# A change to a kernel

A Trainium2 kernel in Tile for eight cores. Each change is traced through the code before it is run; then its result is given, and at the end why.

## The inputs

From the reference program:

~~~python
kernel_name = 'mk_vit_tower_d1_tok_img768_r4_1944f4'
~~~

The reference program's inputs, by name, type and shape, before any split over the cores:

~~~text
x: bfloat16 [32, 3, 96, 96]
L0_tok_ln1_g: bfloat16 [768]
L0_tok_ln1_b: bfloat16 [768]
L0_tok_Wl: bfloat16 [768, 192]
L0_tok_bl: bfloat16 [192]
L0_tok_ln2_g: bfloat16 [192]
L0_tok_ln2_b: bfloat16 [192]
L0_attn_W_qkv: bfloat16 [192, 576]
L0_attn_b_qkv: bfloat16 [576]
L0_attn_W_out: bfloat16 [192, 192]
L0_attn_b_out: bfloat16 [192]
L0_ffn_w_router: bfloat16 [192, 8]
L0_ffn_wi: bfloat16 [8, 192, 768]
L0_ffn_wo: bfloat16 [8, 768, 192]
~~~

## The kernel

This version passes the check below. Parts that the changes do not touch are left out, as marked.

~~~python
import ml_dtypes
import numpy as np
from concourse import mybir
from concourse.libnrt import PhysicalAddress, get_dma_mask_from_physical, logical_to_physical_core_id
BF = mybir.dt.bfloat16
F32 = mybir.dt.float32
ACT = mybir.ActivationFunctionType
ALU = mybir.AluOpType
AX = mybir.AxisListType
EPS = 1e-5
NEG = -30000.0
def input_shard_spec():
    return {"x": (("core_a", "core_b", "hbm"), None, None, None)}
class Consts:
    def __init__(self):
        self.cols, self.at, self.n = [], {}, 0
    def add(self, name, a):
        full = np.zeros((128, a.shape[1]), np.float32)
        full[: a.shape[0]] = a
        self.at[name] = (self.n, a.shape[0], a.shape[1])
        self.n += a.shape[1]
        self.cols.append(full)
    def array(self):
        return np.concatenate(self.cols, axis=1)
def make_consts():
    c = Consts()
    c.add("ident", np.eye(128))
    a = np.zeros((100, 36))
    pos = np.zeros((100, 72))
    for i in range(2):
        for q in range(36):
            a[64 * i + q, q + 1 :] = NEG
            pos[64 * i + q, 36 * i + q] = 1
    c.add("aneg", a)
    c.add("aneg3", np.concatenate([np.tile(a, (1, 3)), np.zeros((100, 20))], axis=1))
    c.add("pos", pos)
    sel = np.zeros((24, 8, 128))
    for g in range(8):
        for j in range(3):
            sel[3 * g + j, g, 36 * j : 36 * j + 36] = -1
    c.add("sel", sel.reshape(24, 1024))
    o = np.zeros((108, 2, 128))
    for p in range(108):
        j = p // 36
        for par in range(2):
            o[p, par, 48 * par + 16 * j : 48 * par + 16 * j + 16] = 1
    c.add("oblk", o.reshape(108, 256))
    c.add("tri", np.triu(np.ones((72, 72))))
    c.add("trs", np.triu(np.ones((72, 72)), 1))
    c.add("ones", np.ones((128, 96)))
    c.add("iota", np.tile(np.repeat(np.arange(1, 46) - 64, 8), (72, 1)))
    c.add("mark", np.concatenate([-64 * np.eye(72), np.zeros((72, 56))], axis=1))
    return c
def kernel(tc, ins, outs):
    nc = tc.nc
    out = outs[0]
    C = make_consts()
    cdram = nc.inline_tensor(C.array().astype(ml_dtypes.bfloat16), "cbf")
    km = np.zeros((128, 3), np.float32)
    for p in range(112):
# ... lines 61 to 63 left out
    V, A, G, T, SP = nc.vector, nc.scalar, nc.gpsimd, nc.tensor, nc.sync
    with (
        tc.sbuf_pool(name="w", bufs=1) as wp,
        tc.psum_pool(name="ps", bufs=1) as pp,
    ):
        nbank = [0]
        def bank(i, shape, dt=F32):
            nbank[0] += 1
            return pp.tile(shape, dt, tag=f"b{i}", name=f"ps{nbank[0]}")
        def sb(shape, dt, name):
            return wp.tile(shape, dt, name=name)
        E = mybir.EngineType
        region = tc.manual_schedule(engines={E.PE, E.Activation, E.DVE, E.Pool})
        region.__enter__()
        xt = sb([112, 43, 96], BF, "xt")
        wg = sb([112, 8, 194], BF, "wg")
        fil = sb([128, 512], BF, "fil")
        selt = sb([16, 80], BF, "selt")
        V.memset(selt[:], 0.0)
        V.memset(fil[:].bitcast(F32), 0.0)
        V.memset(xt[32:64, 0:24].bitcast(F32), 0.0)
        V.memset(wg[32:64].bitcast(F32), 0.0)
        def warm(b, n, cols=512):
            f = bank(b, [128, 512])
            for _ in range(n):
                T.matmul(f[:, 0:cols], fil[:, 0:128], fil[:, 0:cols], start=True, stop=True)
        x = ins["x"]
        Wl = ins["L0_tok_Wl"]
        wl = sb([48, 16, 192], BF, "wl")
        gb = sb([16, 2, 48], BF, "gb")
        wl_src = Wl[:, :].rearrange("(p k c) e -> c p k e", c=3, k=16)
        xv = x[:, :, :, :].rearrange("b c (hp p1) w -> c p1 b hp w", p1=16)
        def ldx(eng, c, b):
            eng.dma_start(out=xt[16 * c : 16 * c + 16, 6 * b : 6 * b + 6, :], in_=xv[c, :, b])
        def ldw(eng, c):
            eng.dma_start(out=wl[16 * c : 16 * c + 16], in_=wl_src[c])
        A.preload_act_table_set("natural_log_exp_and_others")
        G.dma_start(out=gb[:, 0], in_=ins["L0_tok_ln1_g"][:].rearrange("(p k) -> p k", p=16))
        G.affine_select(
            out=selt[:],
# ... lines 104 to 109 left out
        )
        G.dma_start(out=gb[:, 1], in_=ins["L0_tok_ln1_b"][:].rearrange("(p k) -> p k", p=16))
        for c in range(3):
            ldw(SP, c)
        ldx(G, 0, 0)
        ldx(G, 1, 0)
        for c, b in ((2, 0), (2, 1), (0, 1), (2, 2), (0, 2), (0, 3), (2, 3)):
            ldx(SP, c, b)
        for c, b in ((1, 1), (1, 2), (1, 3)):
            ldx(G, c, b)
        bl = sb([1, 192], BF, "bl")
        g2 = sb([72, 192], BF, "g2")
        b2 = sb([72, 192], BF, "b2")
        G.dma_start(out=bl[:], in_=ins["L0_tok_bl"][:].rearrange("(o d) -> o d", o=1))
        cb = sb([128, C.n], BF, "cb")
        wr = sb([96, 2, 8], BF, "wr")
        cf = sb([128, 131], F32, "cf")
        wq = sb([97, 2, 576], BF, "wq")
        wo_ = sb([97, 2, 192], BF, "wout")
        SP.dma_start(out=wr[:], in_=ins["L0_ffn_w_router"][:, :].rearrange("(k p) c -> p k c", k=2))
        SP.dma_start(out=wo_[0:96], in_=ins["L0_attn_W_out"][:, :].rearrange("(k p) c -> p k c", k=2))
        SP.dma_start(out=cb[:], in_=cdram[:, :])
        SP.dma_start(out=wq[0:96], in_=ins["L0_attn_W_qkv"][:, :].rearrange("(k p) c -> p k c", k=2))
        SP.dma_start(out=cf[:], in_=fdram[:, :])
        G.dma_start(out=wo_[96:97, 1, :], in_=ins["L0_attn_b_out"][:].rearrange("(o d) -> o d", o=1))
        G.dma_start(out=g2[:], in_=ins["L0_tok_ln2_g"][:].partition_broadcast(72))
        G.dma_start(out=b2[:], in_=ins["L0_tok_ln2_b"][:].partition_broadcast(72))
        G.dma_start(out=wq[96:97, 1, :], in_=ins["L0_attn_b_qkv"][:].rearrange("(o d) -> o d", o=1))
        wia = sb([128, 8, 768], BF, "wia")
        wib = sb([128, 8, 384], BF, "wib")
        wo = sb([128, 8, 2, 3, 192], BF, "wo")
        wi_src = ins["L0_ffn_wi"]
        for e in range(0, 8, 4):
            SP.dma_start(out=wia[:, e : e + 4], in_=wi_src[e : e + 4, 0:128, :].rearrange("e p f -> p e f"))
        for k in range(2):
            SP.dma_start(
                out=wib[64 * k : 64 * k + 64],
                in_=wi_src[:, 128:192, 384 * k : 384 * k + 384].rearrange("e p f -> p e f"),
            )
        for e0, e1 in ((0, 2), (2, 5), (5, 8)):
            SP.dma_start(
                out=wo[:, e0:e1].rearrange("p e k s d -> p (e k) (s d)"),
                in_=ins["L0_ffn_wo"][e0:e1, :, :].rearrange("e (k p s) d -> p (e k) (s d)", k=2, s=3),
            )
        def K(name):
            o, r, n = C.at[name]
            return cb[0:r, o : o + n]
        ident = K("ident")
        aneg, aneg3, pos = K("aneg"), K("aneg3"), K("pos")
        sel = K("sel").rearrange("p (g m) -> p g m", g=8)
        oblk = K("oblk").rearrange("p (a b) -> p a b", a=2)
        def wide(name):
            o = C.at[name][0]
            return cb[0:72, o : o + 128]
        tri, trs, mark, o72 = wide("tri"), wide("trs"), wide("mark"), wide("ones")
        iota = K("iota").rearrange("p (c e) -> p c e", e=8)
        identf = cf[:, 0:128]
        kmask = cf[0:128, 128:131]
        eps = sb([128, 1], F32, "eps")
        V.memset(eps[:], EPS)
        on = sb([112, 96], BF, "on")
        V.memset(on[:], 1.0)
        V.memset(wg[0:48, :, 192:193], 1.0)
        V.memset(wg[64:112, :, 192:193], 1.0)
        xnT = sb([97, 2, 144], BF, "xnT")
        aT = sb([97, 2, 256], BF, "aT")
        xz = sb([97, 2, 3, 4, 128], BF, "xz")
        vblk = [sb([108, 2, 2, 2, 128], BF, f"vblk{pr}") for pr in range(2)]
        kb = [sb([128, 4, 128], BF, f"kb{hh}") for hh in range(2)]
        wqk = sb([97, 2, 2, 2, 128], BF, "wqk")
        wkm = sb([97, 2, 512], BF, "wkm")
# ... lines 181 to 183 left out
        def sm(name, shape, dt=F32):
            return wp.tile(shape, dt, name=name)
        def rstd_of(name, var_ap, shape):
            ln, r = sm(name + "l", shape), sm(name + "r", shape)
            A.activation(ln[:], var_ap, ACT.Ln, bias=eps[0:72])
            A.activation(r[:], ln[:], ACT.Exp, scale=-0.5)
            return r
        A.copy(
            xz[:].rearrange("p c j i m -> p (c j i m)").bitcast(F32).rearrange("p (a b) -> p a b", b=256),
            fil[0:97].bitcast(F32).unsqueeze(1).to_broadcast([97, 6, 256]),
        )
        V.memset(wqk[:].bitcast(F32), 0.0)
        V.memset(wkm[:].bitcast(F32), 0.0)
        V.memset(xt[:, 24:43].bitcast(F32), 0.0)
        warm(7, 5)
        gp = bank(0, [48, 16])
        gq = bank(4, [48, 16])
        gbk = gb[:].rearrange("p g (k c) -> p g k c", c=3)
        def spread(dst, which):
            for c in range(3):
                T.matmul(dst[:], selt[:, 32 - 16 * c : 80 - 16 * c], gbk[:, which, :, c], start=(c == 0), stop=(c == 2))
        gs = sb([48, 16], F32, "gs")
        b1s = sb([48, 16], BF, "b1s")
# ... lines 207 to 211 left out
        for k in range(8):
            if k == 2:
                V.tensor_copy(b1s[:], gq[:])
            for s in range(2):
# ... lines 216 to 218 left out
                if who == "V":
                    V.tensor_scalar(o, i, g, None, ALU.mult)
                else:
                    A.activation(o, i, ACT.Copy, scale=g)
        Bp, cp_ = bank(1, [72, 192]), bank(3, [72, 192])
        for k in range(16):
            T.matmul(Bp[:], b1s[:, k : k + 1].to_broadcast([48, 72]), wl[:, k], start=(k == 0), stop=False)
        for k in range(8):
            T.matmul(cp_[:], on[:, 0:72], wg[:, k, 0:192], start=(k == 0), stop=(k == 7))
        for r0, r1_ in ((0, 12), (12, 24)):
            V.tensor_copy(xt[64:112, r0:r1_, 0:88], xt[0:48, r0:r1_, 8:96])
        xw = xt[:].rearrange("p r (w k) -> p (r w) k", k=16)
        yb = [bank(i, [128, 193]) for i in (2, 6)]
        y = [b[0:72] for b in yb]
        e2 = bank(0, [72, 2])
        Br, cs = sb([72, 192], F32, "Br"), sb([72, 192], F32, "cs")
        xsq = sb([112, 72, 8], F32, "xsq")
        xs2 = sb([112, 72], BF, "xs2")
        xq1 = sb([112, 8, 72], BF, "xq1")
        A.activation(xsq[:], xw[:, 0:144:2, 0:8], ACT.Square)
        A.copy(cs[:], cp_[:])
        A.activation(xq1[:].rearrange("p k w -> p w k"), xw[:, 1:144:2, 0:8], ACT.Square)
        woc = sb([97, 2, 192], BF, "woc")
        wjk = sb([97, 2, 192], BF, "wjk")
        wnm = sb([97, 2], F32, "wnm")
        def y_of(t, ks):
            for k in ks:
                T.matmul(yb[t][:], xw[:, t:256:2, k], wg[:, k, 0:193], start=(k == 0), stop=(k == 7))
        def e2_of(t):
            if t == 0:
                T.matmul(e2[:, 0:1], xs2[:], on[:, 0:1], start=True, stop=True)
            else:
                for k in range(8):
                    T.matmul(e2[:, 1:2], xq1[:, k], on[:, 0:1], start=(k == 0), stop=(k == 7))
        def red():
            with nc.allow_low_precision("partial sums of squares feed a bf16 matmul"):
                V.tensor_reduce(xs2[:], xsq[:], AX.X, ALU.add)
        def per_t(name, shape, dt=F32):
            return [sb(shape, dt, f"{name}{t}") for t in range(2)]
        nmu, msq, var = per_t("nmu", [72, 1]), per_t("msq", [72, 1]), per_t("var", [72, 1])
        z, yy, u, h, hc = (per_t(n, [72, 192]) for n in ("z", "yy", "u", "h", "hc"))
        lnt, r1, r2, r3w = per_t("lnt", [72, 3]), per_t("r1", [72, 1]), per_t("r2", [72, 1]), per_t("r3w", [72, 96], BF)
        st2, st3 = per_t("st2", [72, 6]), per_t("st3", [72, 6])
        mv2, mv3 = per_t("mv2", [72, 2]), per_t("mv3", [72, 2])
        def nmu_of(t):
            V.tensor_scalar(nmu[t][:], y[t][:, 192:193], -1.0 / 768, None, ALU.mult)
        def msq_of(t):
            V.scalar_tensor_tensor(msq[t][:], y[t][:, 192:193], -1.0 / 768, nmu[t][:], ALU.mult, ALU.mult)
        def mom(t):
            nmu_of(t)
            msq_of(t)
        def var_of(t):
            V.scalar_tensor_tensor(var[t][:], e2[:, t : t + 1], 1.0 / 768, msq[t][:], ALU.mult, ALU.subtract)
            A.activation(lnt[t][:, 0:1], var[t][:], ACT.Ln, bias=eps[0:72])
            A.activation(r1[t][:], lnt[t][:, 0:1], ACT.Exp, scale=-0.5)
        e2s, nm2 = sm("e2s", [72, 1]), sm("nm2", [72, 1])
        def var_1():
            V.tensor_scalar(nm2[:], y[1][:, 192:193], -1.0 / 768**2, None, ALU.mult)
            nmu_of(1)
            V.scalar_tensor_tensor(var[1][:], y[1][:, 192:193], nm2[:], e2s[:], ALU.mult, ALU.add)
            A.activation(lnt[1][:, 0:1], var[1][:], ACT.Ln, bias=eps[0:72])
            A.activation(r1[1][:], lnt[1][:, 0:1], ACT.Exp, scale=-0.5)
        def z_of(t):
            V.scalar_tensor_tensor(z[t][:], cs[:], nmu[t][:], y[t][:, 0:192], ALU.mult, ALU.add)
        def yy_of(t):
            V.scalar_tensor_tensor(yy[t][:], z[t][:], r1[t][:], Br[:], ALU.mult, ALU.add)
        def ln2(t):
            V.bn_stats(st2[t][:], yy[t][:])
        def ln2b(t):
            V.bn_aggr(mv2[t][:], st2[t][:])
            A.activation(lnt[t][:, 1:2], mv2[t][:, 1:2], ACT.Ln, bias=eps[0:72])
            A.activation(r2[t][:], lnt[t][:, 1:2], ACT.Exp, scale=-0.5)
        def u_of(t):
            V.scalar_tensor_tensor(u[t][:], yy[t][:], mv2[t][:, 0:1], g2[:], ALU.subtract, ALU.mult)
        def h_of(t):
            V.scalar_tensor_tensor(h[t][:], u[t][:], r2[t][:], b2[:], ALU.mult, ALU.add)
        def ln3(t):
            V.bn_stats(st3[t][:], h[t][:])
        def hc_of(t):
            V.tensor_scalar(hc[t][:], h[t][:], mv3[t][:, 0:1], None, ALU.subtract)
        def qk_weights(kc):
            r = 96 + kc
            src = wq[0:r, kc, 288:384].rearrange("p (a j c) -> p a j c", a=2, j=3)
            for a in range(2):
                dst = wkm[0:r, kc, 64 * a : 64 * a + 432].rearrange("p (j x) -> p j x", x=144)[:, :, 0:16]
                G.tensor_copy(dst, src[:, a])
            for qk in range(2):
                src = wq[0:r, kc, 192 * qk : 192 * qk + 192].rearrange("p (h a c) -> p h a c", h=2, a=2)
                dst = wqk[0:r, kc, qk].rearrange("p h (a c) -> p h a c", a=2)[:, :, :, 0:48]
                G.tensor_copy(dst, src)
        wrs = bank(5, [96, 8])
        woT = bank(4, [96, 2, 2, 98], BF)
        wrc = sb([96, 2, 8], F32, "wrc")
        wrp = sb([96, 2, 2, 8], BF, "wrp")
        woTs = sb([96, 2, 2, 98], BF, "woTs")
        wrss = sb([96, 8], F32, "wrss")
        y_of(0, range(8))
        T.matmul(Bp[:], on[0:1, 0:72], bl[:], start=False, stop=True)
        A.copy(Br[:], Bp[:])
        red()
        mom(0)
        e2_of(0)
        var_of(0)
        z_of(0)
        for kc in range(2):
            r = 96 + kc
            A.activation(
                wjk[0:r, kc], wo_[0:r, kc], ACT.Copy, scale=-1.0 / 192, accum_out=wnm[0:r, kc : kc + 1]
            )
        y_of(1, range(4))
        e2_of(1)
        V.tensor_scalar(e2s[:], e2[:, 1:2], 1.0 / 768, None, ALU.mult)
        y_of(1, range(4, 8))
        for kc in range(2):
            T.matmul(wrs[:], on[0:96, :], wr[:, kc], start=(kc == 0), stop=(kc == 1))
        for dh in range(2):
            for kc in range(2):
                r = 96 + kc
                T.transpose(woT[:, dh, kc, 0:r], wo_[0:r, kc, 96 * dh : 96 * dh + 96], ident[0:r, 0:r])
        rawh = sb([8, 2, 72], F32, "rawh")
        rawp = sb([8, 2, 2, 128], BF, "rawp")
        G.memset(xnT[96:97, 1, :], 1.0)
        for hh in range(2):
            G.memset(aT[:, hh, 144:256].bitcast(F32), 0.0)
        G.memset(aT[96:97, 1, 0:144], 1.0)
        G.memset(rawp[:].bitcast(F32), 0.0)
        for hh in range(2):
            G.memset(kb[hh][:].bitcast(F32), 0.0)
        for pr in range(2):
            G.memset(vblk[pr][:].bitcast(F32), 0.0)
        for j in range(3):
            G.memset(xz[96:97, 1, j, :, 36 * j : 36 * j + 36], 1.0)
        yy_of(0)
        ln2(0)
        A.copy(wrss[:], wrs[:])
        var_1()
        z_of(1)
        ln2b(0)
        qk_weights(0)
        G.tensor_scalar(wrss[:], wrss[:], 1.0 / 192, None, ALU.mult)
        G.tensor_tensor(
            out=wrc[:], in0=wr[:], in1=wrss[:].unsqueeze(1).to_broadcast([96, 2, 8]), op=ALU.subtract
        )
        G.tensor_copy(wrp[:, :, 0], wrc[:])
        G.tensor_tensor(out=wrp[:, :, 1], in0=wrc[:], in1=wrp[:, :, 0], op=ALU.subtract)
        A.copy(woTs[:, :, 0, 0:96], woT[:, :, 0, 0:96])
        A.copy(woTs[:, :, 1, 0:97], woT[:, :, 1, 0:97])
        warm(7, 8)
        wrf = sb([97, 2, 2, 9], F32, "wrf")
        wor = sb([97, 2, 2, 9], BF, "wor")
        u_of(0)
        yy_of(1)
        ln2(1)
        ln2b(1)
        u_of(1)
        h_of(0)
        h_of(1)
        qk_weights(1)
        for t in range(2):
            ln3(t)
        for t in range(2):
            V.bn_aggr(mv3[t][:], st3[t][:])
        for t in range(2):
            A.activation(lnt[t][:, 2:3], mv3[t][:, 1:2], ACT.Ln, bias=eps[0:72])
        for t in range(2):
            A.activation(r3w[t][:], lnt[t][:, 2:3].to_broadcast([72, 96]), ACT.Exp, scale=-0.5)
        for t in range(2):
            hc_of(t)
        S = [[bank(((1, 2), (7, 3))[hh][par], [100, 2, 3, 36]) for par in range(2)] for hh in range(1)]
        def s_mask(hh):
            for par in range(2):
                T.matmul(
                    S[hh][par][:].rearrange("p t j k -> p (t j) k"),
                    ident[0:100, 0:100],
                    aneg.unsqueeze(1).to_broadcast([100, 6, 36]),
                    start=True,
                    stop=True,
                )
        warm(7, 3)
        opb = [bank((5, 4)[t], [128, 488]) for t in range(2)]
        for t in range(2):
            T.matmul(opb[t][:], fil[:, 0:128], fil[:, 0:488], start=True, stop=True)
        s_mask(0)
        warm(7, 1)
        htp = [bank((0, 6)[t], [96, 2, 72]) for t in range(2)]
        r3p = bank(3, [96, 2, 72])
        hT = per_t("hT", [96, 2, 72])
        op = [o[0:72, 0:192] for o in opb]
        rhp = [o[0:8, 192:264] for o in opb]
        def op_h(t):
            T.matmul(op[t], ident[0:72, 0:72], hcp[t][:, 0], start=True, stop=False, skip_group_check=True)
            T.matmul(op[t], ident[0:72, 0:72], hcp[t][:, 1], start=False, stop=True, skip_group_check=True)
        def to_T(t):
            for kc in range(2):
                T.transpose(htp[t][:, kc], hc[t][:, 96 * kc : 96 * kc + 96], identf[0:72, 0:72])
        def to_r3(t):
            T.matmul(r3p[:, t], r3w[t][:], ident[0:72, 0:72], start=True, stop=True)
        def to_xnT(t):
            V.tensor_tensor(
                out=xnT[0:96, :, t::2],
                in0=hT[t][:],
                in1=r3p[:, t].unsqueeze(1).to_broadcast([96, 2, 72]),
                op=ALU.mult,
            )
        def raw_h(t):
            for kc in range(2):
                T.matmul(rhp[t], wrc[:, kc], hT[t][:, kc], start=(kc == 0), stop=(kc == 1))
        for t in range(2):
            to_T(t)
        for t in range(2):
            A.copy(hT[t][:], htp[t][:])
        for t in range(2):
            to_r3(t)
        hcp = per_t("hcp", [72, 2, 192], BF)
        for t in range(2):
            G.tensor_copy(hcp[t][:, 0], hc[t][:])
            G.tensor_tensor(out=hcp[t][:, 1], in0=hc[t][:], in1=hcp[t][:, 0], op=ALU.subtract)
        wrr = bank(7, [97, 2, 2, 8])
        for kc in range(2):
            r = 96 + kc
            for dh in range(2):
                T.matmul(
                    wrr[0:r, kc], woTs[:, dh, kc, 0:r], wrp[:, dh], start=(dh == 0), stop=(dh == 1)
                )
        for t in range(2):
            to_xnT(t)
        A.copy(wrf[0:96, 0, :, 0:8], wrr[0:96, 0])
        A.copy(wrf[0:97, 1, :, 0:8], wrr[0:97, 1])
        raw_h(0)
        raw_h(1)
        for j in range(3):
            G.tensor_copy(
                xz[0:96, :, j, :, 36 * j : 36 * j + 36],
                xnT[0:96].rearrange("p c (i q) -> p c i q", i=4),
            )
        for kc in range(2):
            r = 96 + kc
            G.tensor_tensor(
                out=wrf[0:r, kc, 0, 0:8], in0=wrf[0:r, kc, 0, 0:8], in1=wrf[0:r, kc, 1, 0:8], op=ALU.add
            )
            G.tensor_scalar(wrf[0:r, kc, 0, 8:9], wnm[0:r, kc : kc + 1], -1.0, None, ALU.mult)
            G.tensor_copy(wor[0:r, kc, 0], wrf[0:r, kc, 0])
            G.tensor_tensor(out=wor[0:r, kc, 1], in0=wrf[0:r, kc, 0], in1=wor[0:r, kc, 0], op=ALU.subtract)
        qs = [sb([128, 144], BF, f"qs{hh}") for hh in range(2)]
        kp, kq = bank(7, [128, 144]), bank(6, [128, 3, 144])
        qp = [bank((3, 0)[hh], [128, 144]) for hh in range(2)]
        xnr = [xnT[0 : 96 + kc, kc] for kc in range(2)]
        def proj(dst, w):
            for kc in range(2):
                T.matmul(dst, w(kc, 96 + kc), xnr[kc], start=(kc == 0), stop=(kc == 1))
        proj(kp[:], lambda kc, r: wqk[0:r, kc, 1, 0])
        V.tensor_tensor(
            out=kb[0][:, :, 0:108].rearrange("p i (j k) -> p i j k", j=3),
            in0=kp[:].rearrange("p (i k) -> p i k", i=4).unsqueeze(2).to_broadcast([128, 4, 3, 36]),
            in1=kmask.unsqueeze(1).unsqueeze(3).to_broadcast([128, 4, 3, 36]),
            op=ALU.mult,
        )
        proj(qp[0][:], lambda kc, r: wqk[0:r, kc, 0, 0])
        A.copy(qs[0][:], qp[0][:])
        for j in range(3):
            proj(kq[:, j], lambda kc, r: wkm[0:r, kc, 128 * j : 128 * j + 128])
        A.activation(
            kb[1][:, :, 0:108].rearrange("p i (j k) -> p i j k", j=3),
            kq[:].rearrange("p j (i k) -> p i j k", i=4),
            ACT.Copy,
            scale=0.25,
        )
        for kc in range(2):
            r = 96 + kc
            A.activation(woc[0:r, kc], wo_[0:r, kc], ACT.Identity, bias=wnm[0:r, kc : kc + 1])
        proj(qp[1][:], lambda kc, r: wqk[0:r, kc, 0, 1])
        V.tensor_copy(qs[1][:], qp[1][:])
        mx = sb([100, 2, 2, 2, 3], BF, "mx")
        for t in range(2):
            A.copy(rawh[:, t], rhp[t])
        G.tensor_copy(rawp[:, 0, :, 0:72], rawh[:])
        G.tensor_tensor(out=rawp[:, 1, :, 0:72], in0=rawh[:], in1=rawp[:, 0, :, 0:72], op=ALU.subtract)
        def s_of(hh):
            for im in range(4):
                for par in range(2):
                    t, i, b = im // 2, im % 2, 64 * par
                    T.matmul(
                        S[hh][par][64 * i : 64 * i + 36, t],
                        qs[hh][b : b + 48, 36 * im : 36 * im + 36],
                        kb[hh][b : b + 48, im, 0:108],
                        start=False,
                        stop=True,
                        skip_group_check=True,
                    )
            for par in range(2):
                V.tensor_reduce(mx[:, par, :, hh], S[hh][par][:], AX.X, ALU.max)
        s_of(0)
        S.append([bank((7, 3)[par], [100, 2, 3, 36]) for par in range(2)])
        s_mask(1)
        s_of(1)
        st_ = [bank((0, 6)[par], [128, 2, 4, 36]) for par in range(2)]
        for par in range(2):
            T.matmul(
                st_[par][:].rearrange("p h (t i) q -> p (h t) (i q)", t=2),
                aneg3,
                pos.unsqueeze(1).to_broadcast([100, 4, 72]),
                start=True,
                stop=True,
            )
        for hh in range(2):
            for im in range(4):
                for par in range(2):
                    b = 64 * par
                    T.matmul(
                        st_[par][:, hh, im],
                        kb[hh][b : b + 48, im],
                        qs[hh][b : b + 48, 36 * im : 36 * im + 36],
                        start=False,
                        stop=True,
                        skip_group_check=True,
                    )
        vps = [bank((1, 2)[pr], [128, 2, 4, 3, 16]) for pr in range(2)]
        def v_of(im):
            for j in range(3):
                for kc in range(2):
                    r = 96 + kc
                    T.matmul(
                        vps[im // 2][:, im % 2, :, j],
                        xz[0:r, kc, j, im],
                        wq[0:r, kc, 384:576].rearrange("p (g j d) -> p g j d", g=4, j=3)[:, :, j],
                        start=(kc == 0),
                        stop=(kc == 1),
                    )
        def v_out(pr, engs):
            for par, eng in enumerate(engs):
                base = vblk[pr][:].rearrange("p i h a c -> p (i h) (a c)")
                eng(
                    base[:, :, 176 * par : 176 * par + 48],
                    vps[pr][0:108].rearrange("p i (h a) j d -> p (i h) a (j d)", h=2)[:, :, par],
                )
        v_of(0)
        mxT = sb([24, 128], BF, "mxT")
        tp = bank(7, [24, 100], BF)
        T.transpose(tp[:], mx[:].rearrange("p a t h j -> p (a t h j)"), ident[0:100, 0:100])
        V.tensor_copy(mxT[:, 0:100], tp[:])
# ... lines 559 to 576 left out
        for hh in range(2):
            for par in range(2):
                A.activation(pT[par][:, hh], st_[par][:, hh], ACT.Exp)
        v_out(1, (V.tensor_copy, V.tensor_copy))
        dn = [bank((3, 7)[hh], [128, 144]) for hh in range(2)]
        av = [bank((1, 2)[hh], [128, 144]) for hh in range(2)]
        ld, rd = per_t("ld", [96, 144]), per_t("rd", [96, 144])
        for hh in range(2):
            for par in range(2):
# ... lines 586 to 591 left out
                )
            A.activation(ld[hh][:], dn[hh][0:96], ACT.Ln)
        warm(6, 1)
        for hh in range(2):
            A.activation(rd[hh][:], ld[hh][:], ACT.Exp, scale=-1.0)
        for hh in range(2):
            for im in range(4):
                for par in range(2):
                    T.matmul(
                        av[hh][:, 36 * im : 36 * im + 36],
                        vblk[im // 2][:, im % 2, hh, par],
                        pT[par][0:108, hh, im],
                        start=(par == 0),
                        stop=(par == 1),
                    )
        for hh in range(2):
            V.tensor_tensor(out=aT[0:96, hh, 0:144], in0=av[hh][0:96], in1=rd[hh][:], op=ALU.mult)
        op_h(1)
        rawb = bank(0, [128, 2, 9])
        raw = rawb[0:72]
        for pt in range(2):
            for t in range(2):
                T.matmul(
                    rawb[:, t, 0:8],
                    rawp[:, pt, t],
                    ident[0:8, 0:8],
                    start=(t == 0 and pt == 0),
# ... lines 619 to 621 left out
        def logit(hh):
            r = 96 + hh
            for t in range(2):
                for pt in range(2):
                    T.matmul(
                        rawb[:, t],
                        aT[0:r, hh, t::2],
                        wor[0:r, hh, pt],
                        start=False,
                        stop=True,
                        skip_group_check=True,
                    )
        def oproj(hh):
            r = 96 + hh
            for t in range(2):
                T.matmul(
                    opb[t][:, 0:192], aT[0:r, hh, t::2], woc[0:r, hh], start=False, stop=True, skip_group_check=True
                )
        for hh in range(2):
            logit(hh)
        for hh in range(2):
            oproj(hh)
        warm(7, 1)
        xn2 = per_t("xn2", [72, 192], BF)
        top = sb([72, 2, 8], F32, "top")
        M = sb([72, 2, 2, 8], BF, "M")
        var4 = sm("var4", [72, 2])
        for t in range(2):
            V.max(top[:, t], raw[:, t, 0:8])
        V.tensor_tensor(
            out=M[:],
            in0=raw[:, :, 0:8].unsqueeze(2).to_broadcast([72, 2, 2, 8]),
            in1=top[:, :, 0:2].unsqueeze(3).to_broadcast([72, 2, 2, 8]),
            op=ALU.is_equal,
        )
        ex, dl = sb([72, 2, 8], F32, "ex"), sb([72, 2, 8], F32, "dl")
        den, rden, gr = sm("den", [72, 2]), sm("rden", [72, 2]), sm("gr", [72, 2])
        mean = per_t("mean", [72, 1])
        V.tensor_tensor(
            out=dl[:], in0=raw[:, :, 0:8], in1=top[:, :, 0:1].to_broadcast([72, 2, 8]), op=ALU.subtract
        )
        for t in range(2):
            V.tensor_tensor(out=mean[t][:], in0=raw[:, t, 8:9], in1=mv3[t][:, 0:1], op=ALU.add)
        for t in range(2):
            A.copy(xn2[t][:], op[t])
        sqj = per_t("sqj", [72, 192])
        for t in range(2):
            A.activation(sqj[t][:], op[t], ACT.Square, scale=192.0**-0.5, accum_out=var4[:, t : t + 1])
        r4 = rstd_of("r4", var4[:], [72, 2])
        pbb = bank(3, [128, 2, 2, 8])
        pb = pbb[0:72]
        T.matmul(
            pbb[:].rearrange("p t k e -> p t (k e)"),
            tri,
            M[:, 0].rearrange("p k e -> p (k e)").unsqueeze(1).to_broadcast([72, 2, 16]),
            start=True,
            stop=True,
# ... lines 679 to 681 left out
        for t in range(2):
            T.matmul(
                pbb[:, :, 1],
                o72,
                M[:, t, 0].unsqueeze(1).to_broadcast([72, 2, 8]),
                start=False,
                stop=True,
# ... lines 689 to 692 left out
        D = per_t("D", [72, 45, 8], BF)
        De = per_t("De", [72, 8, 64], BF)
        for t in range(2):
            G.memset(De[t][:].bitcast(F32), 0.0)
        G.memset(ht[:].bitcast(F32), 0.0)
        G.memset(every[:].bitcast(F32), 0.0)
        pf = sb([72, 2, 8], BF, "pf")
        V.tensor_reduce(pf[:], pb.rearrange("p t k e -> p t e k"), AX.X, ALU.min)
        def slots(t):
            V.tensor_tensor(
                out=D[t][:],
                in0=iota,
                in1=pf[:, t].unsqueeze(1).to_broadcast([72, 45, 8]),
                op=ALU.is_equal,
            )
# ... lines 708 to 711 left out
        V.tensor_tensor(out=dl[:], in0=dl[:], in1=r4[:].unsqueeze(2).to_broadcast([72, 2, 8]), op=ALU.mult)
# ... lines 713 to 716 left out
        for t in range(2):
            T.matmul(eps_[1][:], xn2[t][:, 64:192], D[t][:], start=(t == 0), stop=(t == 1))
        def ein_out(eng, e0, e1):
            eng(ein[0][:, e0:e1], eps_[0][:].rearrange("p c e -> p e c")[:, e0:e1])
        ein_out(A.copy, 0, 1)
# ... lines 722 to 724 left out
        def ein1_out(k, eng):
            eng(ein[1][64 * k : 64 * k + 64], eps_[1][64:128].rearrange("p c e -> p e c"))
# ... lines 727 to 730 left out
        G.tensor_tensor(out=gr[:], in0=rden[:], in1=r4[:], op=ALU.mult)
        gate = sb([72, 2, 8], BF, "gate")
        G.tensor_tensor(out=gate[:], in0=ex[:], in1=gr[:].unsqueeze(2).to_broadcast([72, 2, 8]), op=ALU.mult)
        groups = ((0, 2, 1, 3), (2, 5, 7, 2), (5, 8, 0, 6))
        hp = []
        for e0, e1, b0, b1 in groups:
            hp.append([bank(b, [128, e1 - e0, 3, 45]) for b in (b0, b1)])
        def first(g, k, ea, eb):
            e0 = groups[g][0]
            for e, s in ((e, s) for e in range(ea, eb) for s in range(3)):
                T.matmul(
                    hp[g][k][:, e - e0, s],
                    wia[:, e, 384 * k + s : 384 * k + 384 : 3],
                    ein[0][:, e],
                    start=(e == e0 and s == 0),
                    stop=False,
                    skip_group_check=True,
                )
# ... lines 749 to 770 left out
        for (e0, e1, _, _), hg in zip(groups, hp):
# ... lines 772 to 788 left out
        for pr in range(4):
# ... lines 790 to 805 left out
        for pr in range(4):
# ... lines 807 to 832 left out
        SP.dma_start(out=ov[:, 0], in_=res[:].rearrange("p t d -> p (t d)"))
        SP.dma_start(out=ov[:, 1:8], in_=every[:].rearrange("p r t d -> p r (t d)"))
~~~

## The check

Each version is built for the chip and then run in the instruction-level simulator with its race detector on. The run must end, and the outputs must be finite and agree with the reference within bounds. A version can fail by a data race, a semaphore race, a deadlock, NaN or inf, wrong values, a read of memory that it has not written, or a refusal by the build. The simulator fills memory that was never written with NaN and refuses most reads of bytes that still belong to an earlier tile. Tile gives a tile its slot at its first write; tiles of one tag take their slots in the order in which the code first writes them, while other ready work may be reordered; a deadlock over slots is found when the kernel is built.

## Change 1, to the kernel above

~~~diff
--- before.py
+++ after.py
@@ -128,11 +128,12 @@
         wo_ = sb([97, 2, 192], BF, "wout")
         SP.dma_start(out=wr[:], in_=ins["L0_ffn_w_router"][:, :].rearrange("(k p) c -> p k c", k=2))
         SP.dma_start(out=wo_[0:96], in_=ins["L0_attn_W_out"][:, :].rearrange("(k p) c -> p k c", k=2))
-        SP.dma_start(out=cb[:], in_=cdram[:, :])
+        SP.dma_start(out=cb[:, 0:128], in_=cdram[:, 0:128])
         SP.dma_start(out=wq[0:96], in_=ins["L0_attn_W_qkv"][:, :].rearrange("(k p) c -> p k c", k=2))
+        SP.dma_start(out=cb[:, 128:], in_=cdram[:, 128:])
         SP.dma_start(out=cf[:], in_=fdram[:, :])
+        G.dma_start(out=g2[:], in_=ins["L0_tok_ln2_g"][:].partition_broadcast(72))
         G.dma_start(out=wo_[96:97, 1, :], in_=ins["L0_attn_b_out"][:].rearrange("(o d) -> o d", o=1))
-        G.dma_start(out=g2[:], in_=ins["L0_tok_ln2_g"][:].partition_broadcast(72))
         G.dma_start(out=b2[:], in_=ins["L0_tok_ln2_b"][:].partition_broadcast(72))
         G.dma_start(out=wq[96:97, 1, :], in_=ins["L0_attn_b_qkv"][:].rearrange("(o d) -> o d", o=1))
         wia = sb([128, 8, 768], BF, "wia")
@@ -146,7 +147,7 @@
                 out=wib[64 * k : 64 * k + 64],
                 in_=wi_src[:, 128:192, 384 * k : 384 * k + 384].rearrange("e p f -> p e f"),
             )
-        for e0, e1 in ((0, 2), (2, 5), (5, 8)):
+        for e0, e1 in ((0, 4), (4, 8)):
             SP.dma_start(
                 out=wo[:, e0:e1].rearrange("p e k s d -> p (e k) (s d)"),
                 in_=ins["L0_ffn_wo"][e0:e1, :, :].rearrange("e (k p s) d -> p (e k) (s d)", k=2, s=3),
@@ -192,9 +193,12 @@
             xz[:].rearrange("p c j i m -> p (c j i m)").bitcast(F32).rearrange("p (a b) -> p a b", b=256),
             fil[0:97].bitcast(F32).unsqueeze(1).to_broadcast([97, 6, 256]),
         )
+        A.copy(
+            xt[:, 24:43].rearrange("p (o r) k -> p o (r k)", o=1).bitcast(F32),
+            fil[0:112, 0:32].bitcast(F32)[:, 0:1].unsqueeze(2).to_broadcast([112, 1, 912]),
+        )
         V.memset(wqk[:].bitcast(F32), 0.0)
         V.memset(wkm[:].bitcast(F32), 0.0)
-        V.memset(xt[:, 24:43].bitcast(F32), 0.0)
         warm(7, 5)
         gp = bank(0, [48, 16])
         gq = bank(4, [48, 16])
@@ -230,36 +234,32 @@
         xw = xt[:].rearrange("p r (w k) -> p (r w) k", k=16)
         yb = [bank(i, [128, 193]) for i in (2, 6)]
         y = [b[0:72] for b in yb]
-        e2 = bank(0, [72, 2])
-        Br, cs = sb([72, 192], F32, "Br"), sb([72, 192], F32, "cs")
-        xsq = sb([112, 72, 8], F32, "xsq")
-        xs2 = sb([112, 72], BF, "xs2")
-        xq1 = sb([112, 8, 72], BF, "xq1")
-        A.activation(xsq[:], xw[:, 0:144:2, 0:8], ACT.Square)
-        A.copy(cs[:], cp_[:])
-        A.activation(xq1[:].rearrange("p k w -> p w k"), xw[:, 1:144:2, 0:8], ACT.Square)
+        e2b = bank(0, [128, 2])
+        e2 = e2b[0:72]
+        xq = [sb([112, 640], BF, f"xq{t}") for t in range(2)]
+        for t in range(2):
+            G.memset(xq[t][:, 576:640].bitcast(F32), 0.0)
+        def sq_of(t):
+            A.activation(
+                xq[t][:, 0:576].rearrange("p (k w) -> p w k", k=8), xw[:, t:144:2, 0:8], ACT.Square
+            )
+        sq_of(0)
         woc = sb([97, 2, 192], BF, "woc")
-        wjk = sb([97, 2, 192], BF, "wjk")
         wnm = sb([97, 2], F32, "wnm")
         def y_of(t, ks):
             for k in ks:
                 T.matmul(yb[t][:], xw[:, t:256:2, k], wg[:, k, 0:193], start=(k == 0), stop=(k == 7))
         def e2_of(t):
-            if t == 0:
-                T.matmul(e2[:, 0:1], xs2[:], on[:, 0:1], start=True, stop=True)
-            else:
-                for k in range(8):
-                    T.matmul(e2[:, 1:2], xq1[:, k], on[:, 0:1], start=(k == 0), stop=(k == 7))
-        def red():
-            with nc.allow_low_precision("partial sums of squares feed a bf16 matmul"):
-                V.tensor_reduce(xs2[:], xsq[:], AX.X, ALU.add)
+            for k in range(8):
+                T.matmul(
+                    e2b[:, t : t + 1], xq[t][:, 72 * k : 72 * k + 128], on[:, 0:1], start=(k == 0), stop=(k == 7)
+                )
         def per_t(name, shape, dt=F32):
             return [sb(shape, dt, f"{name}{t}") for t in range(2)]
         nmu, msq, var = per_t("nmu", [72, 1]), per_t("msq", [72, 1]), per_t("var", [72, 1])
         z, yy, u, h, hc = (per_t(n, [72, 192]) for n in ("z", "yy", "u", "h", "hc"))
         lnt, r1, r2, r3w = per_t("lnt", [72, 3]), per_t("r1", [72, 1]), per_t("r2", [72, 1]), per_t("r3w", [72, 96], BF)
-        st2, st3 = per_t("st2", [72, 6]), per_t("st3", [72, 6])
-        mv2, mv3 = per_t("mv2", [72, 2]), per_t("mv3", [72, 2])
+        st3, mv3 = per_t("st3", [72, 6]), per_t("mv3", [72, 2])
         def nmu_of(t):
             V.tensor_scalar(nmu[t][:], y[t][:, 192:193], -1.0 / 768, None, ALU.mult)
         def msq_of(t):
@@ -271,25 +271,26 @@
             V.scalar_tensor_tensor(var[t][:], e2[:, t : t + 1], 1.0 / 768, msq[t][:], ALU.mult, ALU.subtract)
             A.activation(lnt[t][:, 0:1], var[t][:], ACT.Ln, bias=eps[0:72])
             A.activation(r1[t][:], lnt[t][:, 0:1], ACT.Exp, scale=-0.5)
-        e2s, nm2 = sm("e2s", [72, 1]), sm("nm2", [72, 1])
-        def var_1():
-            V.tensor_scalar(nm2[:], y[1][:, 192:193], -1.0 / 768**2, None, ALU.mult)
-            nmu_of(1)
-            V.scalar_tensor_tensor(var[1][:], y[1][:, 192:193], nm2[:], e2s[:], ALU.mult, ALU.add)
-            A.activation(lnt[1][:, 0:1], var[1][:], ACT.Ln, bias=eps[0:72])
-            A.activation(r1[1][:], lnt[1][:, 0:1], ACT.Exp, scale=-0.5)
+        junk = sb([72, 192], F32, "junk")
+        csn, brn = sm("csn", [72, 1]), sm("brn", [72, 1])
+        yn, zn, nm = per_t("yn", [72, 1]), per_t("zn", [72, 1]), per_t("nm", [72, 1])
+        v2 = per_t("v2", [72, 1])
+        def neg_mean(dst, src):
+            A.activation(junk[:], src, ACT.Copy, scale=-1.0 / 192, accum_out=dst[:])
+        def zn_of(t):
+            V.scalar_tensor_tensor(zn[t][:], csn[:], nmu[t][:], yn[t][:], ALU.mult, ALU.add)
+        def nm_of(t):
+            V.scalar_tensor_tensor(nm[t][:], zn[t][:], r1[t][:], brn[:], ALU.mult, ALU.add)
         def z_of(t):
-            V.scalar_tensor_tensor(z[t][:], cs[:], nmu[t][:], y[t][:, 0:192], ALU.mult, ALU.add)
+            V.scalar_tensor_tensor(z[t][:], cp_[:], nmu[t][:], y[t][:, 0:192], ALU.mult, ALU.add)
         def yy_of(t):
-            V.scalar_tensor_tensor(yy[t][:], z[t][:], r1[t][:], Br[:], ALU.mult, ALU.add)
+            V.scalar_tensor_tensor(yy[t][:], z[t][:], r1[t][:], Bp[:], ALU.mult, ALU.add)
         def ln2(t):
-            V.bn_stats(st2[t][:], yy[t][:])
-        def ln2b(t):
-            V.bn_aggr(mv2[t][:], st2[t][:])
-            A.activation(lnt[t][:, 1:2], mv2[t][:, 1:2], ACT.Ln, bias=eps[0:72])
+            A.activation(junk[:], yy[t][:], ACT.Square, bias=nm[t][:], accum_out=v2[t][:])
+            A.activation(lnt[t][:, 1:2], v2[t][:], ACT.Ln, scale=1.0 / 192, bias=eps[0:72])
             A.activation(r2[t][:], lnt[t][:, 1:2], ACT.Exp, scale=-0.5)
         def u_of(t):
-            V.scalar_tensor_tensor(u[t][:], yy[t][:], mv2[t][:, 0:1], g2[:], ALU.subtract, ALU.mult)
+            V.scalar_tensor_tensor(u[t][:], yy[t][:], nm[t][:], g2[:], ALU.add, ALU.mult)
         def h_of(t):
             V.scalar_tensor_tensor(h[t][:], u[t][:], r2[t][:], b2[:], ALU.mult, ALU.add)
         def ln3(t):
@@ -309,81 +310,73 @@
         wrs = bank(5, [96, 8])
         woT = bank(4, [96, 2, 2, 98], BF)
         wrc = sb([96, 2, 8], F32, "wrc")
-        wrp = sb([96, 2, 2, 8], BF, "wrp")
+        wrp = sb([96, 2, 17], BF, "wrp")
         woTs = sb([96, 2, 2, 98], BF, "woTs")
         wrss = sb([96, 8], F32, "wrss")
+        rawh = sb([8, 2, 72], F32, "rawh")
+        rawp = sb([8, 2, 2, 128], BF, "rawp")
+        wrf = sb([97, 2, 9], F32, "wrf")
+        wrx = sb([97, 2, 17], F32, "wrx")
+        wor = sb([97, 2, 2, 9], BF, "wor")
+        G.memset(xnT[96:97, 1, :], 1.0)
+        G.memset(wrp[:, :, 16:17], -1.0)
+        qk_weights(0)
+        qk_weights(1)
         y_of(0, range(8))
+        e2_of(0)
         T.matmul(Bp[:], on[0:1, 0:72], bl[:], start=False, stop=True)
-        A.copy(Br[:], Bp[:])
-        red()
+        y_of(1, range(8))
+        neg_mean(csn, cp_[:])
+        sq_of(1)
         mom(0)
-        e2_of(0)
         var_of(0)
         z_of(0)
+        neg_mean(yn[0], y[0][:, 0:192])
+        neg_mean(brn, Bp[:])
+        e2_of(1)
+        zn_of(0)
+        mom(1)
+        var_of(1)
+        yy_of(0)
+        nm_of(0)
+        neg_mean(yn[1], y[1][:, 0:192])
+        ln2(0)
+        z_of(1)
+        zn_of(1)
+        yy_of(1)
+        nm_of(1)
+        u_of(0)
         for kc in range(2):
-            r = 96 + kc
-            A.activation(
-                wjk[0:r, kc], wo_[0:r, kc], ACT.Copy, scale=-1.0 / 192, accum_out=wnm[0:r, kc : kc + 1]
-            )
-        y_of(1, range(4))
-        e2_of(1)
-        V.tensor_scalar(e2s[:], e2[:, 1:2], 1.0 / 768, None, ALU.mult)
-        y_of(1, range(4, 8))
-        for kc in range(2):
-            T.matmul(wrs[:], on[0:96, :], wr[:, kc], start=(kc == 0), stop=(kc == 1))
+            T.matmul(wrs[:], on[0:96, 0:96], wr[:, kc], start=(kc == 0), stop=(kc == 1))
         for dh in range(2):
             for kc in range(2):
                 r = 96 + kc
                 T.transpose(woT[:, dh, kc, 0:r], wo_[0:r, kc, 96 * dh : 96 * dh + 96], ident[0:r, 0:r])
-        rawh = sb([8, 2, 72], F32, "rawh")
-        rawp = sb([8, 2, 2, 128], BF, "rawp")
-        G.memset(xnT[96:97, 1, :], 1.0)
-        for hh in range(2):
-            G.memset(aT[:, hh, 144:256].bitcast(F32), 0.0)
-        G.memset(aT[96:97, 1, 0:144], 1.0)
-        G.memset(rawp[:].bitcast(F32), 0.0)
-        for hh in range(2):
-            G.memset(kb[hh][:].bitcast(F32), 0.0)
-        for pr in range(2):
-            G.memset(vblk[pr][:].bitcast(F32), 0.0)
-        for j in range(3):
-            G.memset(xz[96:97, 1, j, :, 36 * j : 36 * j + 36], 1.0)
-        yy_of(0)
-        ln2(0)
+        ln2(1)
         A.copy(wrss[:], wrs[:])
-        var_1()
-        z_of(1)
-        ln2b(0)
-        qk_weights(0)
+        u_of(1)
         G.tensor_scalar(wrss[:], wrss[:], 1.0 / 192, None, ALU.mult)
         G.tensor_tensor(
             out=wrc[:], in0=wr[:], in1=wrss[:].unsqueeze(1).to_broadcast([96, 2, 8]), op=ALU.subtract
         )
-        G.tensor_copy(wrp[:, :, 0], wrc[:])
-        G.tensor_tensor(out=wrp[:, :, 1], in0=wrc[:], in1=wrp[:, :, 0], op=ALU.subtract)
+        G.tensor_copy(wrp[:, :, 0:8], wrc[:])
+        G.tensor_tensor(out=wrp[:, :, 8:16], in0=wrc[:], in1=wrp[:, :, 0:8], op=ALU.subtract)
         A.copy(woTs[:, :, 0, 0:96], woT[:, :, 0, 0:96])
         A.copy(woTs[:, :, 1, 0:97], woT[:, :, 1, 0:97])
+        for hh in range(2):
+            G.memset(kb[hh][:].bitcast(F32), 0.0)
         warm(7, 8)
-        wrf = sb([97, 2, 2, 9], F32, "wrf")
-        wor = sb([97, 2, 2, 9], BF, "wor")
-        u_of(0)
-        yy_of(1)
-        ln2(1)
-        ln2b(1)
-        u_of(1)
         h_of(0)
+        ln3(0)
         h_of(1)
-        qk_weights(1)
-        for t in range(2):
-            ln3(t)
-        for t in range(2):
-            V.bn_aggr(mv3[t][:], st3[t][:])
+        V.bn_aggr(mv3[0][:], st3[0][:])
+        ln3(1)
+        hc_of(0)
+        V.bn_aggr(mv3[1][:], st3[1][:])
+        hc_of(1)
         for t in range(2):
             A.activation(lnt[t][:, 2:3], mv3[t][:, 1:2], ACT.Ln, bias=eps[0:72])
-        for t in range(2):
             A.activation(r3w[t][:], lnt[t][:, 2:3].to_broadcast([72, 96]), ACT.Exp, scale=-0.5)
-        for t in range(2):
-            hc_of(t)
         S = [[bank(((1, 2), (7, 3))[hh][par], [100, 2, 3, 36]) for par in range(2)] for hh in range(1)]
         def s_mask(hh):
             for par in range(2):
@@ -433,7 +426,7 @@
         for t in range(2):
             G.tensor_copy(hcp[t][:, 0], hc[t][:])
             G.tensor_tensor(out=hcp[t][:, 1], in0=hc[t][:], in1=hcp[t][:, 0], op=ALU.subtract)
-        wrr = bank(7, [97, 2, 2, 8])
+        wrr = bank(7, [97, 2, 17])
         for kc in range(2):
             r = 96 + kc
             for dh in range(2):
@@ -442,10 +435,12 @@
                 )
         for t in range(2):
             to_xnT(t)
-        A.copy(wrf[0:96, 0, :, 0:8], wrr[0:96, 0])
-        A.copy(wrf[0:97, 1, :, 0:8], wrr[0:97, 1])
+        A.copy(wrx[0:96, 0], wrr[0:96, 0])
+        A.copy(wrx[0:97, 1], wrr[0:97, 1])
         raw_h(0)
         raw_h(1)
+        for j in range(3):
+            G.memset(xz[96:97, 1, j, :, 36 * j : 36 * j + 36], 1.0)
         for j in range(3):
             G.tensor_copy(
                 xz[0:96, :, j, :, 36 * j : 36 * j + 36],
@@ -453,12 +448,11 @@
             )
         for kc in range(2):
             r = 96 + kc
-            G.tensor_tensor(
-                out=wrf[0:r, kc, 0, 0:8], in0=wrf[0:r, kc, 0, 0:8], in1=wrf[0:r, kc, 1, 0:8], op=ALU.add
-            )
-            G.tensor_scalar(wrf[0:r, kc, 0, 8:9], wnm[0:r, kc : kc + 1], -1.0, None, ALU.mult)
-            G.tensor_copy(wor[0:r, kc, 0], wrf[0:r, kc, 0])
-            G.tensor_tensor(out=wor[0:r, kc, 1], in0=wrf[0:r, kc, 0], in1=wor[0:r, kc, 0], op=ALU.subtract)
+            G.tensor_scalar(wnm[0:r, kc : kc + 1], wrx[0:r, kc, 16:17], 1.0 / 192, None, ALU.mult)
+            G.tensor_tensor(out=wrf[0:r, kc, 0:8], in0=wrx[0:r, kc, 0:8], in1=wrx[0:r, kc, 8:16], op=ALU.add)
+            G.tensor_scalar(wrf[0:r, kc, 8:9], wrx[0:r, kc, 16:17], -1.0 / 192, None, ALU.mult)
+            G.tensor_copy(wor[0:r, kc, 0], wrf[0:r, kc])
+            G.tensor_tensor(out=wor[0:r, kc, 1], in0=wrf[0:r, kc], in1=wor[0:r, kc, 0], op=ALU.subtract)
         qs = [sb([128, 144], BF, f"qs{hh}") for hh in range(2)]
         kp, kq = bank(7, [128, 144]), bank(6, [128, 3, 144])
         qp = [bank((3, 0)[hh], [128, 144]) for hh in range(2)]
@@ -491,6 +485,12 @@
         mx = sb([100, 2, 2, 2, 3], BF, "mx")
         for t in range(2):
             A.copy(rawh[:, t], rhp[t])
+        for pr in range(2):
+            G.memset(vblk[pr][:].bitcast(F32), 0.0)
+        for hh in range(2):
+            G.memset(aT[:, hh, 144:256].bitcast(F32), 0.0)
+        G.memset(aT[96:97, 1, 0:144], 1.0)
+        G.memset(rawp[:].bitcast(F32), 0.0)
         G.tensor_copy(rawp[:, 0, :, 0:72], rawh[:])
         G.tensor_tensor(out=rawp[:, 1, :, 0:72], in0=rawh[:], in1=rawp[:, 0, :, 0:72], op=ALU.subtract)
         def s_of(hh):
~~~

### Trace

**Step 1. The diff by hunk.**
- DMA hunk: `cb` loads in two column pieces; the `g2` and `wo_[96:97]` loads swap.
- `wo` loads as (0,4),(4,8).
- The zeroing of `xt[:, 24:43]` moves from V to A, with `fil` as source.
- `xsq`, `xs2`, `xq1`, `Br`, `cs`, `wjk` go; `xq[t]` [112, 640] and `e2b` [128, 2] in bank 0 come.
- `e2_of` becomes eight matmuls for both t.
- `st2`, `mv2`, `e2s`, `nm2` and `var_1` go; `junk`, `csn`, `brn`, `yn`, `zn`, `nm`, `v2` come. `z_of` and `yy_of` read `cp_` (bank 3) and `Bp` (bank 1).
- `wrp` becomes [96, 2, 17], `wrr` [97, 2, 17]; `wrx` is new, `wrf` loses a dimension, and `wnm` comes from `wrx`.
- Memsets of `aT`, `rawp`, `kb`, `vblk`, `xz` move later; `qk_weights` moves earlier.

**Step 2. Loads.** Does any column of `cb` stay unwritten? The pieces are 0:128 and 128:C.n. `ident` is added first with 128 columns, so it is exactly the first piece. For `wo`, (0,4) and (4,8) cover all eight experts, and both sides slice with the same e0:e1.

**Step 3. Zeroing `xt`.** Rows 24:43 hold 19*96 = 1824 bf16, which is 912 fp32 words. The output is [112, 1, 912]. The source `fil[0:112, 0:32]` is 16 words; one is kept and broadcast to [112, 1, 912]. `V.memset(fil[:].bitcast(F32), 0.0)` writes it first. `y_of` reads `xt` later in the code.

**Step 4. Squares.** The view of `xq[t]` gives [112, 72, 8], and `xw[:, t:144:2, 0:8]` is also [112, 72, 8]. Does the 128-wide weight slice run off the tile? k=0 reads 0:128, k=3 reads 216:344, k=7 reads 504:632, under 640. Columns 576:640 are cleared by `G.memset(xq[t][:, 576:640].bitcast(F32), 0.0)`, so the last slice has no NaN. Output rows 72:128 are finite but meaningless; `e2 = e2b[0:72]` excludes them.

**Step 5. Two groups in bank 0.** `e2_of(1)` starts with `start=(k == 0)`. Does it destroy column 0? The Trainium skill's PSUM page says that the first matmul clears written bits over the bank, not data. Group 0 has ended, so its column keeps its sum. `var_of(0)` reads the same tile on V, and Tile orders PE against V within one PSUM tile.

**Step 6. LN algebra.** `csn`, `yn` and `brn` are negative means, since `neg_mean` accumulates with scale -1/192. `zn = csn*nmu + yn` is minus the mean of z; `nm = zn*r1 + brn` is minus the mean of yy. `ln2` accumulates (yy+nm)² over 192 columns, and Ln scales by 1/192. `u_of` now adds `nm` where it subtracted the mean. Variance and centring agree with the old values.

**Step 7. Operands of `z_of`.** The line is `V.scalar_tensor_tensor(z[t][:], cp_[:], nmu[t][:], y[t][:, 0:192], ...)`. `cp_` is bank 3; `y[t]` is bank 2 or 6. Both tensor inputs are PSUM, where the removed `cs` was SBUF. The Trainium skill's PSUM page states that VectorE takes at most one tensor input from PSUM, and that the chip reads the second as zeros without an error. On silicon, z would therefore lose its y term. The same page gives no refusal for this form. The Trainium skill does not say whether the simulator reproduces the zero read, nor whether the build tests it. This remains the open risk.

**Step 8. Other PSUM pairs.** `yy_of` has z in SBUF and `Bp` in PSUM. `var_of` has `e2` in PSUM and `msq` in SBUF. `msq_of` has y and `nmu`. `zn_of` and `nm_of` use SBUF only. `z_of` alone has the pair.

**Step 9. Bank lifetimes.** Bank 1 passes from `Bp` to `S[0][0]`; the last `Bp` read, `yy_of(1)`, precedes `s_mask(0)`. Bank 3 passes from `cp_` to `r3p`; `z_of(1)` precedes it. Bank 0 passes from `e2b` to `htp[0]` after `var_of(1)`; bank 6 passes from y[1] to `htp[1]` after `z_of(1)`. Code order leaves no inverted first write.

**Step 10. Can the engines form a cycle?** PE issues `y_of(0)`, `e2_of(0)`, the `bl` matmul, `y_of(1)`, then `e2_of(1)`. The last needs `sq_of(1)` on A, behind `neg_mean(csn, cp_[:])`, which needs only earlier PE work. V's `var_of(0)` needs `e2_of(0)`. A's two activations inside `var_of(0)` follow `sq_of(1)`. V's `zn_of(0)` needs `yn[0]`, issued on A before it. Every edge points backward in code. G's earlier `qk_weights` waits for DMAs already issued and for V memsets; G's `xq` memsets precede it.

**Step 11. Bank sharing by A and V.** `neg_mean(yn[0], ...)` on A and `z_of(0)` on V read one bank. Could they collide? They are accesses by two engines to one PSUM tile, which Tile orders, reads included. `junk` is written only by A.

**Step 12. Router weights.** `wrp[:, :, 16:17]` is -1; 0:8 and 8:16 get the two precision parts before `wrr`. Each `wrr` row is 17 fp32. Column 16 is minus the row sum of W_out, so 1/192 gives the old `wnm`, and -1/192 gives the old column 8. kc=0 reads 96 rows and kc=1 reads 97, matching both copies into `wrx`. G touches only SBUF. `wnm` is written before the `woc` bias reads it.

**Step 13. Moved memsets.** `kb` is cleared before V writes `kb[0]`; `xz[96:97]` before `v_of`; `vblk` before `v_out`; `rawp` immediately before its copies; `aT` before V writes it. `xnT[96:97]` is set before any projection. Surviving reads of `mv3` have their writers; printed lines no longer name `cs`, `Br`, `mv2` or `e2s`. Omitted lines are not judged.

**Step 14. Weighing.** Shapes, values, lifetimes and ordering close. The riskiest new access is step 7's PSUM pair. It breaks a chip rule, but one that the chip reports without an error, and no stated item of the check tests for it; if modelled, it would give wrong values. No line closes it. The riskiest new access that a line does close is the read past 576 in `xq`, by the G memset. A pass is somewhat more likely than not, with `z_of` as the main doubt.

Verdict before the run: it passes the check (chance of passing: 57 in 100).

### Result

The version was refused by the build.

~~~text
AssertionError: scalar_tensor_tensor: in0 and in1 cannot both be in PSUM; an instruction reads at most one non-scalar input from PSUM (copy one to SBUF first)
~~~

## Trying a fix

Step 7 found it: in `z_of`, in0 is `cp_[:]` in bank 3 and in1 is `y[t][:, 0:192]` in bank 2 or 6, the pair in PSUM that the message names. The repair must put one in SBUF; one copy of `cp_` serves both t.

~~~diff
--- before.py
+++ after.py
@@ -272,5 +272,5 @@
             A.activation(lnt[t][:, 0:1], var[t][:], ACT.Ln, bias=eps[0:72])
             A.activation(r1[t][:], lnt[t][:, 0:1], ACT.Exp, scale=-0.5)
-        junk = sb([72, 192], F32, "junk")
+        junk, cs = sb([72, 192], F32, "junk"), sb([72, 192], F32, "cs")
         csn, brn = sm("csn", [72, 1]), sm("brn", [72, 1])
         yn, zn, nm = per_t("yn", [72, 1]), per_t("zn", [72, 1]), per_t("nm", [72, 1])
@@ -283,5 +283,5 @@
             V.scalar_tensor_tensor(nm[t][:], zn[t][:], r1[t][:], brn[:], ALU.mult, ALU.add)
         def z_of(t):
-            V.scalar_tensor_tensor(z[t][:], cp_[:], nmu[t][:], y[t][:, 0:192], ALU.mult, ALU.add)
+            V.scalar_tensor_tensor(z[t][:], cs[:], nmu[t][:], y[t][:, 0:192], ALU.mult, ALU.add)
         def yy_of(t):
             V.scalar_tensor_tensor(yy[t][:], z[t][:], r1[t][:], Bp[:], ALU.mult, ALU.add)
@@ -327,4 +327,5 @@
         T.matmul(Bp[:], on[0:1, 0:72], bl[:], start=False, stop=True)
         y_of(1, range(8))
+        A.copy(cs[:], cp_[:])
         neg_mean(csn, cp_[:])
         sq_of(1)
~~~

`z_of` now has `cs` in SBUF and only `y[t]` in PSUM; no other printed two-input V line has a PSUM pair. `A.copy` needs only earlier PE work and precedes both `z_of` calls, so no cycle appears. `cs` takes 768 bytes per partition, exactly what the removed `cs` took. The refusal came before any run, so the wide `xq` slices, the 17-column router tiles or the tolerance could still hide a second fault. Those lines close in the trace, so a pass is likely. Chance of passing: 85 in 100.

The patched version passed the check.

The patched version passed the whole check, so the run confirms that the refused pair is gone and that no second fault lay behind it. It was not run on a chip. The patch cures the fault and gives up one part of the change: the direct read of `cp_` in `z_of`. The direct read of `Bp` stays. Copying `y[t][:, 0:192]` instead would also do, with one copy for each t.

## Why change 1 failed

The deciding rule is the Trainium skill's, from its PSUM page: a VectorE instruction may take at most one tensor input from PSUM. The build enforces it when the instruction is made, so neither schedule nor data matters. Before the change, `A.copy(cs[:], cp_[:])` staged the column sums in SBUF, and `z_of` read `cs`.

On a chip. The build refuses this version, so no program exists and nothing reaches a chip.

The trace in hindsight. Step 7 found the exact pair and the rule, and step 8 rightly found `z_of` alone. The error came in step 14, which held that "no stated item of the check tests for it". The check lists "a refusal by the build", and a broken operand rule can fall under that item.

So a certain breach was weighed as an uncertain question about how the simulator models it. Two of the outcomes that the trace left open, a refusal by the build and a modelled zero read with wrong values, fail the check, so the forecast should have leaned to a failure. A further sign stood in the diff: the removed lines `A.copy(cs[:], cp_[:])` and `A.copy(Br[:], Bp[:])` had staged these sums in SBUF. For `Bp` the removal was legal, since `z[t]` is in SBUF; for `cp_` it was not.

The counts in steps 3, 4 and 12 hold: 912 fp32 words, a last slice of 504:632, and 17 columns in `wrr`. The patched version keeps those lines and passed.

To carry over. When a change drops an SBUF copy and lets a VectorE instruction read the PSUM tile directly, check where its other tensor input lies. Two PSUM tensor inputs to `scalar_tensor_tensor` are refused when the kernel is built.
